# A change to a kernel

A Trainium2 kernel in raw Bass. Each change is traced through the code before it is run; then its result is given, and at the end why.

## The inputs

From the reference program:

~~~python
kernel_name = 'mk_macaron_d1_jaxref_r8_55cd96'
~~~

The reference program's inputs, by name, type and shape:

~~~text
L0_attn_x: float32 [8, 512, 128]
L0_attn_w_qkv: float32 [3072, 128]
L0_attn_w_fproj: float32 [64, 32]
L0_attn_b_fproj: float32 [64]
L0_attn_w_out: float32 [128, 1024]
L0_attn_b_out: float32 [128]
L0_ffn_gate_w: float32 [8, 128]
L0_ffn_we_gate: float32 [8, 128, 128]
L0_ffn_we_up: float32 [8, 128, 128]
L0_ffn_we_down: float32 [8, 128, 128]
L0_ffn_ws_gate: float32 [256, 128]
L0_ffn_ws_up: float32 [256, 128]
L0_ffn_ws_down: float32 [128, 256]
~~~

## The kernel

This version passes the check below. Parts that the changes do not touch are left out, as marked.

~~~python
from contextlib import ExitStack
import concourse.bass as bass
from concourse import mybir
F32 = mybir.dt.float32
F32R = mybir.dt.float32r
BF16 = mybir.dt.bfloat16
I32 = mybir.dt.int32
ALU = mybir.AluOpType
ACT = mybir.ActivationFunctionType
AX = mybir.AxisListType
P = 128
B, T, D = 8, 512, 128
TT = T // P
HEADS, DH = 16, 64
INNER = HEADS * DH
PAIRS = HEADS // 2
NF = 32
E, NSH, TOPK = 8, 2, 2
GROUPS = NSH + E
CAPACITY = -(-5 * B * T * TOPK // (4 * E))
EPS = 1e-5
QSCALE = DH ** -0.5
UNITS = 2 * TT
PARTS = 4
# ... lines 25 to 33 left out
class Steps:
    def __init__(self, eng, sem, base=0):
        self.eng, self.sem, self.base, self.n = eng, sem, base, 0
    def mark(self, ins):
        ins.then_inc(self.sem, 1)
        self.n += 1
    def wait(self):
        self.eng.wait_ge(self.sem, self.base + self.n)
# ... lines 42 to 44 left out
def macaron(nc, x, w_gate_up, w_down, gate_t, w_qk, w_v, w_out, b_out, fproj, bproj,
            rope, fourier, consts, consts_b, sel, out):
    with ExitStack() as ctx:
        def sb(name, shape, dt=F32):
            return ctx.enter_context(nc.sbuf_tensor(name, shape, dt))
        def sem(name):
            return ctx.enter_context(nc.semaphore(name))
        x_tok = sb("x_tok", [P, B, TT, D])
# ... lines 53 to 56 left out
        gate_w = sb("gate_w", [P, E])
        gate_hi = sb("gate_hi", [P, E], F32R)
        gate_lo = sb("gate_lo", [P, E], F32R)
        qk_hi = sb("qk_hi", [P, PAIRS, PARTS, P], F32R)
        qk_lo = sb("qk_lo", [P, PAIRS, PARTS, P], F32R)
        v_hi = sb("v_hi", [P, INNER], F32R)
        v_lo = sb("v_lo", [P, INNER], F32R)
        wo = sb("wo", [P, PAIRS, D])
        bo = sb("bo", [P, 1])
        rope_t = sb("rope_t", [P, 2, T])
        fenc = sb("fenc", [P, 2, T])
        ident = sb("ident", [P, P])
# ... lines 69 to 71 left out
        lower = sb("lower", [P, E, E])
        sel_b = sb("sel_b", [P, E, P], BF16)
        x_hi = sb("x_hi", [P, T], F32R)
        x_lo = sb("x_lo", [P, T], F32R)
# ... lines 76 to 85 left out
        v_all = work[:, 0:4096].rearrange("p (t n) -> p t n", t=TT)
        pt = work[:, 4096:].rearrange("p (g h k q) -> p g h k q", g=2, h=2, k=TT)
        st_qk = work[:, 0:PAIRS * PARTS * P].rearrange("p (a b n) -> p a b n", a=PAIRS, b=PARTS)
        st_v = work[:, 4096:4096 + INNER]
        st_gu = work[:, 4096 + INNER:4096 + INNER + 2 * GROUPS * P]
        prob = sb("prob", [P, NP, T])
        act_g, prod = prob[:, 0:2, :], prob[:, 2:4, :]
        comb_t = sb("comb_t", [P, T], BF16)
# ... lines 94 to 102 left out
        o_t = sb("o_t", [P, 2, T])
        q_st = sb("q_st", [P, 2, 2, T], F32R)
        k_hh = sb("k_hh", [P, 2, 2, T], F32R)
        k_ll = sb("k_ll", [P, 2, 2, T], F32R)
        hid_hi, hid_lo = k_hh[:, 0], k_ll[:, 0]
        rope_tmp = sb("rope_tmp", [P, PARTS, T])
        neg_max = sb("neg_max", [P, 2, UNITS])
        den = sb("den", [P, 2, UNITS])
        rec = sb("rec", [P, 3, UNITS])
        rec3 = sb("rec3", [P, 2, SPLIT3, 2, TT], BF16)
        rec_all = sb("rec_all", [P, T])
        st_down = work[:, 4096 + INNER + 2 * GROUPS * P:4096 + INNER + 3 * GROUPS * P]
        free = 4096 + INNER + 3 * GROUPS * P
        fourier_s, fproj_s = work[0:NF, free:free + T], work[0:NF, free + T:free + T + P]
# ... lines 117 to 122 stand in the diff
        dve_step = {ph: sem(f"dve_step_{ph}") for ph in ("setup", "f1", "att", "f2")}
        stored = sem("stored")
        q_split = sem("q_split")
        k_own_low = sem("k_own_low")
        k_far_high = sem("k_far_high")
# ... lines 128 to 136 stand in the diff
                sp.dma_start(x_tok[:, b], x[b].rearrange("(t p) d -> p t d", p=P)).then_inc(in_x, 16)
            sp.dma_start(work[:, 0:PAIRS * PARTS * P], w_qk).then_inc(in_att, 16)
# ... lines 139 to 176 stand in the diff
            if n == 0:
                for t in range(TT):
                    steps.mark(nc.vector.bn_stats(stats[:, t, :], xb(t)))
            elif n == 1:
                steps.mark(nc.vector.tensor_tensor(mv[:, :, 0], even[:, :, 1], odd[:, :, 1], ALU.add))
                steps.mark(nc.vector.tensor_tensor(mv[:, :, 1], even[:, :, 1], odd[:, :, 1], ALU.subtract))
                steps.mark(nc.vector.tensor_tensor(ve[:], even[:, :, 2], odd[:, :, 2], ALU.add))
            elif n == 2:
                steps.mark(nc.vector.tensor_scalar(mean[:], mv[:, :, 0], 0.5, None, ALU.mult))
                steps.mark(nc.vector.tensor_scalar(rs[:], ve[:], 1.0 / D, EPS, ALU.mult, ALU.add))
                steps.mark(nc.vector.tensor_tensor(nt[:, 0, :], mv[:, :, 1], mv[:, :, 1], ALU.mult))
            elif n == 3:
                steps.mark(nc.vector.scalar_tensor_tensor(ve[:], nt[:, 0, :], 0.25, rs[:], ALU.mult, ALU.add))
            elif n == 4:
                steps.mark(nc.vector.tensor_scalar(rsi[:], ve[:].bitcast(I32), 1, None, ALU.logical_shift_right))
            elif n == 5:
                steps.mark(nc.vector.tensor_scalar(rs[:].bitcast(I32), rsi[:], -1, RSQRT_MAGIC, ALU.mult, ALU.add))
            elif n < LN_STAGES - 1:
                if n % 3 == 0:
                    steps.mark(nc.vector.tensor_tensor(nt[:, 0, :], ve[:], rs[:], ALU.mult))
                    steps.mark(nc.vector.tensor_scalar(nt[:, 2, :], rs[:], -0.5, None, ALU.mult))
                elif n % 3 == 1:
                    steps.mark(nc.vector.tensor_tensor(nt[:, 1, :], nt[:, 0, :], rs[:], ALU.mult))
                else:
                    steps.mark(nc.vector.scalar_tensor_tensor(rs[:], nt[:, 1, :], -3.0, nt[:, 2, :],
                                                              ALU.add, ALU.mult))
            else:
                for t in range(TT):
                    last = nc.vector.tensor_scalar(xn[:, t, :], xb(t), mean[:, t:t + 1], rs[:, t:t + 1],
                                                   ALU.subtract, ALU.mult)
# ... lines 207 to 213 left out
        def ffn(tag, last, follow=None):
            s = {n: sem(f"{tag}_{n}") for n in (
# ... lines 216 to 219 left out
            G, U, C = (bank[0], bank[1]), (bank[2], bank[3]), (bank[4], bank[5])
            Y, M = bank[6], bank[7]
            YT = C[1]
            M_log = M[:, 0:TT * E]
            M_comb = M[0:SPLIT3 * E, 0:T // 2].bitcast(BF16)
            step_sem, route_sem = dve_step[tag], sem(f"{tag}_route_step")
            x2_hi, x2_lo = q_st[:, 0], q_st[:, 1]
            hid = work[:, 4096 + INNER:4096 + INNER + NH * T].rearrange("p (n t) -> p n t", n=NH)
# ... lines 228 to 230 left out
            NORM_EARLY_AT = {5: range(0, 1), 6: range(1, 4), 7: range(4, 7), 8: range(7, 9), 9: range(9, 11)}
            NORM_AT = {0: range(11, 13), 1: range(13, 15), 2: range(15, 16)}
            ROUTE_EARLY_AT = {6: range(0, 2), 7: range(2, 5), 8: range(5, 6), 9: range(6, 8)}
            ROUTE_AT = {0: range(8, 14), 1: range(14, 20)}
            FRONT_AT, GATE_AT, LOGITS_AT, EXP_AT, POSITIONS_AT, COMBINE_AT = 4, 6, 6, 7, 2, 3
            def groups(eng, step, end):
                for k in range(OPEN):
                    step(0, k, False, True)
                with eng.Fori(0, B - 1) as b:
# ... lines 240 to 243 left out
                for k in range(OPEN, GROUPS):
                    step(B - 1, k, True, False)
                end(B)
# ... lines 247 to 250 left out
            def of_batch(ap, b):
                return ap[:, bass.ds(b & 1, 1), :].rearrange("p a t -> p (a t)")
            def pe(pe):
                def front(b):
                    pe.wait_ge(s["xn_ready"], b + 1)
                    for t in range(TT):
                        ins = nc.tensor.transpose(M[:, t * P:(t + 1) * P], xn[:, t, :], ident[:])
                    ins.then_inc(s["xt_ps"], 1)
                def gate(b):
                    pe.wait_ge(s["x_hi_ready"], b + 1)
                    pe.wait_ge(s["x_lo_ready"], b + 1)
                    for n, (w, a) in enumerate(((gate_hi, x2_hi), (gate_hi, x2_lo), (gate_lo, x2_hi))):
                        ins = nc.tensor.matmul(M[0:E, :], w[:], of_batch(a, b), start=(n == 0), stop=(n == 2))
                    ins.then_inc(s["logits_t"], 1)
                def turn_logits(b):
                    pe.wait_ge(s["logits_copied"], b + 1)
                    for t in range(TT):
                        ins = nc.tensor.transpose(M[:, t * P:(t + 1) * P], log_t[:, t * P:(t + 1) * P], ident[:])
                    ins.then_inc(s["logits"], 1)
# ... lines 270 to 308 left out
                def project(b, k, before):
# ... lines 310 to 312 left out
                    for n, (w, a) in enumerate(((down_hi, hid_hi), (down_lo, hid_hi), (down_hi, hid_lo))):
                        ins = nc.tensor.matmul(Y[:], w[:, k, :], a[:, k % 2, :], start=(k == 0 and n == 0),
                                               stop=(k == GROUPS - 1 and n == 2))
                    ins.then_inc(s["y_ps"], 1)
                def transpose_y(b):
                    pe.wait_ge(s["y_copied"], b)
                    pe.wait_ge(s["hidden"], b * E)
                    for t in range(TT):
                        ins = nc.tensor.transpose(YT[:, t * P:(t + 1) * P], y_f[:, t * P:(t + 1) * P], ident[:])
                    ins.then_inc(s["yt_ps"], 1)
                def between(b, k, before, more):
                    if k == GATE_AT and more:
                        gate(b + 1)
# ... lines 326 to 333 left out
                def step(b, k, before, more):
# ... lines 335 to 339 left out
                    if follow and not more:
                        follow["tensor"](pe, k)
                    if more:
                        if k == FRONT_AT:
                            front(b + 1)
                        if k == LOGITS_AT:
                            turn_logits(b + 1)
                def end(b):
                    weights(b - 1, GROUPS - 2)
                    weights(b - 1, GROUPS - 1)
                    for k in range(LAG_Y):
# ... lines 351 to 364 stand in the diff
                    act.wait_ge(s["xt_ps"], b + 1)
                    nc.scalar.activation(of_batch(x2_hi, b), M[:], ACT.Copy).then_inc(s["x_hi_ready"], 1)
                def copy_logits(b):
                    act.wait_ge(s["logits_t"], b + 1)
                    nc.scalar.activation(log_t, M[:], ACT.Copy).then_inc(s["logits_copied"], 1)
                def exponentials(b):
                    act.wait_ge(s["shifted"], b + 1)
                    nc.scalar.activation(route[:, 1], route[:, 0], ACT.Exp).then_inc(s["exps"], 1)
# ... lines 373 to 377 left out
                def hidden_high(b, k, before):
# ... lines 379 to 384 left out
                    nc.scalar.activation(hid_hi[:, k % 2, :], hid[:, k % NH, :], ACT.Copy)\
                      .then_inc(s["hid_hi_ready"], 1)
                def copy_y(b):
                    act.wait_ge(s["y_ps"], b * GROUPS)
                    nc.scalar.activation(y_f, Y[:], ACT.Copy, scale=0.5).then_inc(s["y_copied"], 1)
                def step(b, k, before, more):
                    silu(b, k, before)
                    if more:
                        if k == FRONT_AT:
                            x_high(b + 1)
                        if k == EXP_AT:
                            exponentials(b + 1)
                    if before or k >= 2:
                        hidden_high(*behind(b, k, 2), before)
                    if k == 2 and before:
# ... lines 400 to 405 stand in the diff
                    hidden_high(b - 1, GROUPS - 2, True)
# ... lines 407 to 412 stand in the diff
                    act.wait_ge(q_split, B * PAIRS)
                    act.wait_ge(k_own_low, B * PAIRS)
                    act.wait_ge(k_far_high, B * PAIRS)
                groups(act, step, end)
            def dve(dve):
                big, small_t = (lambda n: route[:, n]), (lambda n: small[:, n, :])
                per_e = lambda ap: ap.unsqueeze(2).broadcast_to([P, TT, E])
                logits = M[:].rearrange("p (t c) -> p t c", t=TT)[:, :, 0:E]
                before_it = M_log.rearrange("p (t e) -> p t e", e=E)
                def x_low(b):
                    dve.wait_ge(s["x_hi_ready"], b + 1)
                    nc.vector.tensor_tensor(of_batch(x2_lo, b), M[:], of_batch(x2_hi, b),
                                            ALU.subtract).then_inc(s["x_lo_ready"], 1)
                def route_stage(n, b):
# ... lines 427 to 431 left out
                    elif n == 1:
                        tt(big(0), logits, per_e(small_t(0)), ALU.subtract).then_inc(s["shifted"], 1)
# ... lines 434 to 438 left out
                    elif n == 4:
                        routed.mark(tt(big(2), big(1), per_e(small_t(2)), ALU.mult))
# ... lines 441 to 445 left out
                    elif n == 6:
                        routed.mark(tt(pair_ge[:], pair_ge[:], lower[:].unsqueeze(1).broadcast_to([P, TT, E, E]),
                                      ALU.mult))
# ... lines 449 to 454 left out
                    elif n == 10:
                        dve.wait_ge(s["masks"], b + 1)
                        routed.mark(tt(big(4), big(2), mask_b[:], ALU.mult))
# ... lines 458 to 465 left out
                    elif n == 14:
                        routed.mark(tt(big(5), big(4), per_e(small_t(5)), ALU.mult))
                    elif n == 15:
                        dve.wait_ge(s["pos"], b + 1)
                        routed.mark(nc.vector.scalar_tensor_tensor(big(6), before_it, float(CAPACITY), big(5),
                                                                  ALU.is_lt, ALU.mult))
# ... lines 472 to 475 left out
                    elif n == 17:
                        routed.mark(tt(big(7), big(6), comb3[:, :, 0, :], ALU.subtract))
                    elif n == 18:
                        routed.mark(nc.vector.tensor_copy(comb3[:, :, 1, :], big(7)))
                    else:
                        tt(comb3[:, :, 2, :], big(7), comb3[:, :, 1, :], ALU.subtract).then_inc(s["comb_parts"], 1)
# ... lines 482 to 486 left out
                def gated(b, k, before):
# ... lines 488 to 496 left out
                    nc.vector.tensor_tensor(dst, act_g[:, k % 2, :], U[k % 2][:],
                                            ALU.mult).then_inc(s["gated"], 1)
                def weighted(b, k):
# ... lines 500 to 503 left out
                    nc.vector.tensor_tensor(hid[:, k % NH, :], prod[:, k % 2, :], C[k % 2][:],
                                            ALU.mult).then_inc(s["hidden"], 1)
                def residual(b):
                    dve.wait_ge(s["yt_ps"], b)
                    xb = x_tok[:, bass.ds(b - 1, 1), :, :].rearrange("p a t d -> p (a t d)")
                    nc.vector.tensor_tensor(xb, YT[:], xb, ALU.add).then_inc(s["x_done"], 1)
                    dve.wait_ge(s["x_done"], b)
                def norm_and_route(norms, b_norm, routes, b_route):
                    for n in range(max(len(norms), len(routes))):
                        if n < len(routes):
                            route_stage(routes[n], b_route)
                        if n < len(norms):
                            ins = norm_stage(steps, norms[n], x_tile(b_norm & (B - 1)))
                            if ins is not None:
                                ins.then_inc(s["xn_ready"], 1)
                def step(b, k, before, more):
                    if k == 3 and before:
                        residual(b)
                    gated(b, k, before)
                    if k == 0 and before:
# ... lines 524 to 529 stand in the diff
                        norm_and_route(NORM_EARLY_AT.get(k, ()), b + 2, ROUTE_EARLY_AT.get(k, ()), b + 1)
# ... lines 531 to 536 stand in the diff
                    weighted(b - 1, GROUPS - 1)
                    residual(b)
                steps, routed = Steps(dve, step_sem), Steps(dve, route_sem)
# ... lines 540 to 556 stand in the diff
                first, first_routed = steps.n, routed.n
                with dve.Fori(0, B - 1) as b:
                    steps = Steps(dve, step_sem, b * LN_STEPS + first)
                    routed = Steps(dve, route_sem, b * ROUTE_STEPS + first_routed)
                    for k in range(OPEN, GROUPS):
                        step(b, k, True, True)
                    for k in range(OPEN):
                        step(b + 1, k, True, True)
                    assert (steps.n, routed.n) == (LN_STEPS, ROUTE_STEPS), (steps.n, routed.n)
                for k in range(OPEN, GROUPS):
                    step(B - 1, k, True, False)
                end(B)
            def pool(pool):
                def hidden_low(b, k, before):
# ... lines 571 to 573 left out
                    nc.gpsimd.tensor_tensor(hid_lo[:, k % 2, :], hid[:, k % NH, :], hid_hi[:, k % 2, :],
                                            ALU.subtract).then_inc(s["hid_lo_ready"], 1)
                for k in range(2):
                    hidden_low(0, k, False)
                with pool.Fori(0, B - 1) as b:
# ... lines 579 to 582 left out
                for k in range(2, GROUPS):
                    hidden_low(B - 1, k, True)
            def sync(sp):
                if last:
                    with sp.Fori(0, B) as b:
                        sp.wait_ge(s["x_done"], b + 1)
                        sp.dma_start(out[bass.ds(b, 1)].rearrange("a (t p) d -> p (a t) d", p=P),
                                     x_tok[:, bass.ds(b, 1)].rearrange("p a t d -> p (a t) d")).then_inc(stored, 16)
                    sp.wait_ge(stored, 16 * B)
            early_steps = []
            def early_norm(dve, n):
                if n == 0:
                    early_steps.append(Steps(dve, step_sem))
                ins = norm_stage(early_steps[0], n, lambda t: x_tok[:, 0, t, :])
                if ins is not None:
                    ins.then_inc(s["xn_ready"], 1)
            return dict(tensor=pe, scalar=act, vector=dve, gpsimd=pool, sync=sync, early_norm=early_norm, x_done=s["x_done"])
        def attention():
            s = {n: sem(f"att_{n}") for n in (
# ... lines 602 to 605 left out
            S, PT = (bank[0], bank[1]), (bank[2], bank[3])
            O, R, J, Y = bank[4], bank[5], bank[6], bank[7]
            R_t = R[0:SPLIT3 * UNITS, 0:P // 2].bitcast(BF16)
            y_end = prob[:, 0, :]
            rec_t = comb_t[:, 0:P]
            step_sem, pool_step = dve_step["att"], sem("pool_step")
            ORDER = (2, 3, 0, 1)
            OWN = (slice(0, DH), slice(DH, P))
# ... lines 614 to 619 stand in the diff
            OPEN_AT = 4
            OPEN = 3
            FRONT_PAIR, FRONT_UNIT = PAIRS - 2, 4
            NORM_AT = [(j, u) for j in range(OPEN, FRONT_PAIR) for u in (1, 3, 5, 6, 7)] + [(FRONT_PAIR, 1)]
# ... lines 624 to 631 stand in the diff
                if k == EARLY_FRONT:
                    pe.wait_ge(s["xn_ready"], 1)
# ... lines 634 to 649 stand in the diff
            def early_dve(dve, k):
                if k == OPEN_AT:
                    early_steps.append(Steps(dve, step_sem))
                for n in EARLY_NORM.get(k, ()):
# ... lines 654 to 669 stand in the diff
            def pairs(eng, pair, end):
                for j in range(OPEN):
                    pair(0, j, min(j, 2), True)
                with eng.Fori(0, B - 1) as b:
                    for j in range(OPEN, PAIRS):
                        pair(b, j, 2, True)
                    for j in range(OPEN):
                        pair(b + 1, j, 2, True)
                for j in range(OPEN, PAIRS):
                    pair(B - 1, j, 2, False)
                end(B - 1)
            def unit_of(b, j, u):
                return b * (PAIRS * UNITS) + (j * UNITS + u)
            def pe(pe):
                def front(b):
                    pe.wait_ge(s["xn_ready"], b + 1)
                    for t in range(TT):
                        ins = nc.tensor.transpose(J[:, t * P:(t + 1) * P], xn[:, t, :], ident[:])
                    ins.then_inc(s["xt_ps"], 1)
                def roped(b, j, i):
                    pe.wait_ge(s["roped"], b * (PAIRS * PARTS) + (j * PARTS + i + 1))
                def project(b, j, i):
                    if i >= 2:
                        roped(b, j, i - 2)
                    for n, (w, a) in enumerate(((qk_hi, x_hi), (qk_lo, x_hi), (qk_hi, x_lo))):
# ... lines 695 to 707 stand in the diff
                    if u == 0:
                        pe.wait_ge(q_split, b * PAIRS + (j + 1))
                        pe.wait_ge(k_own_low, b * PAIRS + (j + 1))
                        pe.wait_ge(k_far_high, b * PAIRS + (j + 1))
                    if not first or u >= 2:
                        pe.wait_ge(s["probs"], unit_of(b, j, u - 1))
                    for i, k in enumerate((k_hh, k_ll)):
                        ins = nc.tensor.matmul(S[u % 2][:], q_st[:, j % 2, h, qt * P:(qt + 1) * P],
                                               k[:, j % 2, h, :], start=(i == 0), stop=(i == 1))
                    ins.then_inc(s["scores"], 1)
                def transposes(b, j, u, first=False):
# ... lines 719 to 721 left out
                    for k in range(TT):
                        ins = nc.tensor.transpose(PT[u % 2][:, k * P:(k + 1) * P],
                                                  prob[:, u % NP, k * P:(k + 1) * P], ident[:])
                    ins.then_inc(s["pt_ps"], 1)
                def apply_v(b, j, k, first=False):
# ... lines 727 to 730 left out
                    for h in range(2):
                        n = 2 * (j % PAIRS) + h
                        ins = nc.tensor.matmul(O[h * DH:(h + 1) * DH, :], v_all[:, k, n * DH:(n + 1) * DH],
# ... lines 734 to 747 left out
                def project_out(b, j):
                    pe.wait_ge(s["o_ready"], b * PAIRS + (j + 1))
                    j = j % PAIRS
                    nc.tensor.matmul(Y[:], wo[:, j, :], o_t[:, j % 2, :], start=(j == 0),
                                     stop=(j == PAIRS - 1)).then_inc(s["y_ps"], 1)
                def transpose_y(b, y):
                    pe.wait_ge(s["y_copied"], b)
                    for t in range(TT):
                        ins = nc.tensor.transpose(Y[:, t * P:(t + 1) * P], y[:, t * P:(t + 1) * P], ident[:])
                    ins.then_inc(s["yt_ps"], 1)
                def pair(b, j, before, more):
                    nxt = more or j < PAIRS - 1
                    batch_before = not (isinstance(b, int) and b == 0)
                    for u in range(UNITS):
# ... lines 762 to 771 left out
                        if (j, u) == (FRONT_PAIR, FRONT_UNIT) and more:
                            roped(b, j + 1, 2)
                            front(b + 1)
                        if j in V_PAIR and u in V_AT and (more or j != PAIRS - 1):
                            if u == V_AT[0]:
                                roped(b, j + 1, 2)
                            values(b + 1 if j == PAIRS - 1 else b, V_PAIR[j], V_AT.index(u))
# ... lines 779 to 805 left out
                    reciprocals(b, j)
                    project_out(b, j)
                    transpose_y(b + 1, y_end)
                pe.wait_ge(w_lo_ready, W_ALL)
                pe.wait_ge(s["x_lo_ready"], 1)
                for i in range(PARTS):
                    if i == 1:
                        pe.wait_ge(ffn1["x_done"], B)
# ... lines 814 to 828 stand in the diff
                    if not first or u >= NP:
                        act.wait_ge(s["pt_ps"], unit_of(b, j, u + 1 - NP))
                    nc.scalar.activation(prob[:, u % NP, :], S[u % 2][:], ACT.Exp,
                                         bias=neg_max[:, j % 2, u:u + 1],
                                         accum_out=den[:, j % 2, u:u + 1]).then_inc(s["probs"], 1)
                def move(b, j, u):
                    h, qt = divmod(u, TT)
                    act.wait_ge(s["pt_ps"], unit_of(b, j, u + 1))
                    nc.scalar.activation(pt[:, j % 2, h, :, qt * P:(qt + 1) * P],
                                         PT[u % 2][:].rearrange("p (k q) -> p k q", q=P),
                                         ACT.Copy).then_inc(s["pt_ready"], 1)
                def far_high(b, j):
                    act.wait_ge(s["added"], b * (2 * PAIRS) + (2 * j + 1))
                    for h in range(2):
                        ins = nc.scalar.activation(k_hh[FAR[h], j % 2, h, :], rope_tmp[OWN[h], 2, :], ACT.Copy)
                    ins.then_inc(k_far_high, 1)
                def copy_reciprocals(b, j):
                    act.wait_ge(s["rec_t_ps"], b * PAIRS + (j + 1))
                    nc.scalar.activation(rec_t[0:SPLIT3 * UNITS, :], R_t, ACT.Copy).then_inc(s["rec_t_ready"], 1)
                def spread_reciprocals(b, j, before):
# ... lines 849 to 851 left out
                    nc.scalar.activation(rec_all[:], R[:], ACT.Copy).then_inc(s["rec_copied"], 1)
                def copy_y(b, to):
                    act.wait_ge(s["y_ps"], b * PAIRS)
                    nc.scalar.activation(to, Y[:], ACT.Identity, bias=bo[:, 0:1]).then_inc(s["y_copied"], 1)
                def pair(b, j, before, more):
                    nxt = more or j < PAIRS - 1
                    batch_before = not (isinstance(b, int) and b == 0)
                    for u in range(UNITS):
                        exponentials(b, j, u, before == 0)
                        if j in V_PAIR and u in V_AT and (more or j != PAIRS - 1):
                            values(b + 1 if j == PAIRS - 1 else b, V_PAIR[j], V_AT.index(u))
# ... lines 863 to 875 left out
                            copy_y(b, y_t)
                def end(b):
                    j = PAIRS - 1
                    for u in range(UNITS - LAG, UNITS):
                        move(b, j, u)
                    copy_reciprocals(b, j)
                    spread_reciprocals(b, j, 2)
                    copy_y(b + 1, y_end)
# ... lines 884 to 890 stand in the diff
                    dve.wait_ge(s["x_hi_ready"], b + 1)
                    nc.vector.tensor_tensor(x_lo[:], J[:], x_hi[:], ALU.subtract).then_inc(s["x_lo_ready"], 1)
                def rope_part(b, j, i):
                    dve.wait_ge(s["qk_ps"], b * (PAIRS * PARTS) + (j * PARTS + i + 1))
                    nc.vector.tensor_tensor(rope_tmp[:, ORDER[i], :], PART_BANK[i][:], rope_t[:, ORDER[i] % 2, :],
                                            ALU.mult).then_inc(s["roped"], 1)
                def k_own_high(b, j):
                    dve.wait_ge(s["added"], b * (2 * PAIRS) + (2 * j + 1))
# ... lines 899 to 901 left out
                def k_far_low(b, j):
                    dve.wait_ge(s["own_high"], b * PAIRS + (j + 1))
                    for h in range(2):
                        steps.mark(nc.vector.tensor_tensor(k_ll[FAR[h], j % 2, h, :], rope_tmp[OWN[h], 2, :],
                                                           k_hh[OWN[h], j % 2, h, :], ALU.subtract))
# ... lines 907 to 910 left out
                def q_low(b, j):
                    steps.wait()
                    for h in range(2):
                        ins = nc.vector.tensor_tensor(q_st[FAR[h], j % 2, h, :], rope_tmp[OWN[h], 0, :],
                                                      q_st[OWN[h], j % 2, h, :], ALU.subtract)
# ... lines 916 to 920 left out
                def reciprocals(b, j, n):
# ... lines 922 to 928 left out
                    elif n == 2:
                        steps.mark(nc.vector.tensor_tensor(rec[:, 1, :], rec[:, 0, :], parts[0], ALU.subtract))
                    elif n == 3:
                        steps.mark(nc.vector.tensor_copy(parts[1], rec[:, 1, :]))
                    else:
                        nc.vector.tensor_tensor(parts[2], rec[:, 1, :], parts[1],
                                                ALU.subtract).then_inc(s["rec_ready"], 1)
                def normalise(b, j):
                    dve.wait_ge(s["o_ps"], b * PAIRS + (j + 1))
                    dve.wait_ge(s["rec_copied"], b * PAIRS + (j + 1))
                    nc.vector.tensor_tensor(o_t[:, j % 2, :], O[:], rec_all[:], ALU.mult).then_inc(s["o_ready"], 1)
                def residual(b):
                    dve.wait_ge(s["yt_ps"], b)
                    which = slice(b - 1, b) if isinstance(b, int) else bass.ds(b - 1, 1)
                    xb = x_tok[:, which, :, :].rearrange("p a t d -> p (a t d)")
                    nc.vector.tensor_tensor(xb, Y[:], xb, ALU.add).then_inc(s["x_done"], 1)
                    dve.wait_ge(s["x_done"], b)
                def pair(b, j, before, more):
                    nxt = more or j < PAIRS - 1
                    batch_before = not (isinstance(b, int) and b == 0)
                    for u in range(UNITS):
# ... lines 950 to 960 left out
                        if (j, u) == (FRONT_PAIR, FRONT_UNIT) and more:
                            x_low(b + 1)
                        if j == 2 and u == 2 and batch_before:
                            residual(b)
                        if more and (j, u) in NORM_AT:
                            ins = norm_stage(steps, NORM_AT.index((j, u)), x_tile(b + 1))
                            if ins is not None:
# ... lines 968 to 979 left out
                dve.wait_ge(w_lo_ready, W_ALL)
# ... lines 981 to 986 left out
                for j in range(OPEN):
                    pair(0, j, min(j, 2), True)
                first = steps.n
                per = LN_STEPS + (REC_STEPS - 1 + 4) * PAIRS
                with dve.Fori(0, B - 1) as b:
                    steps = Steps(dve, step_sem, b * per + first)
                    for j in range(OPEN, PAIRS):
                        pair(b, j, 2, True)
                    for j in range(OPEN):
                        pair(b + 1, j, 2, True)
                    assert steps.n == per, (steps.n, per)
                steps = Steps(dve, step_sem, (B - 1) * per + first)
                for j in range(OPEN, PAIRS):
                    pair(B - 1, j, 2, False)
                end(B - 1)
            def pool(pool):
                def rotate(g, parity):
# ... lines 1004 to 1006 left out
                    steps.link(nc.gpsimd.tensor_tensor(tmp(3), tmp(3), fenc[:, 1, :], ALU.add))
                    nc.gpsimd.tensor_tensor(tmp(2), tmp(2), tmp(3), ALU.add).then_inc(s["added"], 1)
                    pool.wait_ge(s["roped"], g * PARTS + PARTS)
                    steps.link(nc.gpsimd.tensor_tensor(tmp(1), tmp(1), fenc[:, 0, :], ALU.add))
                    nc.gpsimd.tensor_tensor(tmp(0), tmp(0), tmp(1), ALU.add).then_inc(s["added"], 1)
                    pool.wait_ge(s["added"], g * 2 + 2)
                    pool.wait_ge(s["own_high"], g + 1)
                    steps.link(nc.gpsimd.tensor_tensor(k_ll[OWN[0], parity, 0, :], tmp(2)[OWN[0]],
                                                       k_hh[OWN[0], parity, 0, :], ALU.subtract))
                    nc.gpsimd.tensor_tensor(k_ll[OWN[1], parity, 1, :], tmp(2)[OWN[1]],
                                            k_hh[OWN[1], parity, 1, :], ALU.subtract).then_inc(k_own_low, 1)
                    pool.wait_ge(k_own_low, g + 1)
                pool.wait_ge(fenc_ready, 2)
                with pool.Fori(0, B * PAIRS // 2) as two:
# ... lines 1021 to 1027 stand in the diff
        ffn1, ffn2 = ffn("f1", False, follow=att["early"]), ffn("f2", True)
        @block.sync
        def _(sp):
            setup_sync(sp)
            ffn2["sync"](sp)
        @block.scalar
        def _(act):
            setup_act(act)
            ffn1["scalar"](act)
# ... lines 1037 to 1055 left out
def kernel(L0_attn_x, L0_attn_w_qkv, L0_attn_w_fproj, L0_attn_b_fproj, L0_attn_w_out, L0_attn_b_out,
# ... lines 1057 to 1064 left out
    half = DH // 2
    turned = np.r_[2 * np.arange(half) + 1, 2 * np.arange(half)]
    qk = np.stack([wqkv[0], wqkv[0][:, turned], wqkv[1], wqkv[1][:, turned]])
    qk = qk.reshape(PARTS, PAIRS, P, D).transpose(3, 1, 0, 2)
    gate = np.concatenate([a(L0_ffn_ws_gate).reshape(NSH, P, D), a(L0_ffn_we_gate)])
# ... lines 1070 to 1072 left out
    fproj = a(L0_attn_w_fproj).T
    freqs = np.float32(10000.0) ** (-np.arange(0, DH, 2, dtype=np.float32) / np.float32(DH))
    pos = np.arange(T, dtype=np.float32)
    angles = (pos[:, None] * freqs[None, :]).astype(np.float32).astype(np.float64)
    cos = np.repeat(np.cos(angles), 2, axis=1).T
    sin = np.repeat(np.sin(angles), 2, axis=1).T * np.where(np.arange(DH) < half, -1.0, 1.0)[:, None]
# ... lines 1079 to 1082 left out
    fourier = np.concatenate([np.sin(fa), np.cos(fa)]).astype(np.float32)
    ident = np.eye(P, dtype=np.float32)
    lower = np.zeros((P, P), np.float32)
    lower[:, :E * E] = (np.arange(E)[None, :] < np.arange(E)[:, None]).reshape(-1)
    before = np.triu(np.ones((P, P), np.float32), 1)
# ... lines 1088 to 1091 left out
    arrays = {
        "x": a(L0_attn_x),
        "w_gate_up": np.concatenate([gate, up]).transpose(2, 0, 1).reshape(P, -1),
        "w_down": np.concatenate([ws_down, we_down], axis=1).reshape(P, -1),
        "gate_t": a(L0_ffn_gate_w).T,
        "w_qk": qk.reshape(P, -1),
        "w_v": wqkv[2].reshape(INNER, D).T,
        "w_out": a(L0_attn_w_out).reshape(D, PAIRS, P).transpose(2, 1, 0).reshape(P, -1),
        "b_out": a(L0_attn_b_out)[:, None],
        "fproj": np.concatenate([fproj, fproj], axis=1),
        "bproj": np.concatenate([a(L0_attn_b_fproj)] * 2)[:, None],
        "rope": rope.reshape(P, -1),
        "fourier": fourier,
        "consts": np.stack([ident, lower]),
        "consts_b": np.stack([before, ident]).astype(bf),
# ... lines 1107 to 1114 left out
    out = nc.dram_tensor("out", (B, T, D), F32, kind="ExternalOutput").ap()
# ... lines 1116 to 1118 left out
~~~

## The check

Each version is built for the chip and then run in the instruction-level simulator with its race detector on. The run must end, and the outputs must be finite and agree with the reference within bounds. A version can fail by a data race, a semaphore race, a deadlock, NaN or inf, wrong values, a read of memory that it has not written, or a refusal by the build. The simulator fills memory that was never written with NaN and refuses most reads of bytes that still belong to an earlier tile.

## Change 1, to the kernel above

~~~diff
--- before.py
+++ after.py
@@ -117,6 +117,7 @@
         bproj_s = sb("bproj_s", [P, 1])
         bank = [ctx.enter_context(nc.psum_tensor(f"bank{i}", [P, T], F32)) for i in range(8)]
         in_x, in_ffn, in_att, in_small = sem("in_x"), sem("in_ffn"), sem("in_att"), sem("in_small")
+        in_first, in_fourier, in_x0 = sem("in_first"), sem("in_fourier"), sem("in_x0")
         consts_ready = sem("consts_ready")
         w_hi_ready, w_lo_ready = sem("w_hi_ready"), sem("w_lo_ready")
         fenc_ps, fenc_ready = sem("fenc_ps"), sem("fenc_ready")
@@ -128,9 +129,7 @@
         block = ctx.enter_context(nc.Block())
         progs = {e: [] for e in ("sync", "scalar", "vector", "tensor", "gpsimd")}
         def setup_sync(sp):
-            sp.dma_start(x_tok[:, 0], x[0].rearrange("(t p) d -> p t d", p=P)).then_inc(in_x, 16)
-            sp.dma_start(gate_w[:], gate_t).then_inc(in_small, 16)
-            sp.dma_start(ident[:], consts[0]).then_inc(in_small, 16)
+            sp.dma_start(x_tok[:, 0], x[0].rearrange("(t p) d -> p t d", p=P)).then_inc(in_x0, 16)
             sp.dma_start(st_gu, w_gate_up).then_inc(in_ffn, 16)
             sp.dma_start(st_down, w_down).then_inc(in_ffn, 16)
             for b in range(1, B):
@@ -139,38 +138,45 @@
             sp.dma_start(st_v, w_v).then_inc(in_att, 16)
             sp.dma_start(wo[:].rearrange("p g d -> p (g d)"), w_out).then_inc(in_att, 16)
         def setup_act(act):
+            act.dma_start(ident[:], consts[0]).then_inc(in_first, 16)
+            act.dma_start(gate_w[:], gate_t).then_inc(in_first, 16)
+            act.dma_start(fourier_s, fourier).then_inc(in_fourier, 16)
+            act.dma_start(fproj_s, fproj).then_inc(in_fourier, 16)
+            act.dma_start(bproj_s[:], bproj).then_inc(in_fourier, 16)
             act.dma_start(before_b[:], consts_b[0]).then_inc(in_small, 16)
             act.dma_start(ident_b[:], consts_b[1]).then_inc(in_small, 16)
+            act.dma_start(lower[:].rearrange("p a b -> p (a b)"), consts[1][:, 0:E * E]).then_inc(in_small, 16)
             act.dma_start(sel_b[:].rearrange("p e m -> p (e m)"), sel).then_inc(in_small, 16)
-            act.dma_start(lower[:].rearrange("p a b -> p (a b)"), consts[1][:, 0:E * E]).then_inc(in_small, 16)
             act.dma_start(rope_t[:].rearrange("p a t -> p (a t)"), rope).then_inc(in_small, 16)
-            act.dma_start(fourier_s, fourier).then_inc(in_small, 16)
-            act.dma_start(fproj_s, fproj).then_inc(in_small, 16)
-            act.dma_start(bproj_s[:], bproj).then_inc(in_small, 16)
             act.dma_start(bo[:], b_out).then_inc(in_small, 16)
-            act.wait_ge(in_small, 11 * 16)
+            act.wait_ge(in_first, 32)
             nc.scalar.activation(gate_hi[:], gate_w[:], ACT.Copy).then_inc(w_hi_ready, 1)
+            act.wait_ge(in_fourier, 48)
+            act.wait_ge(fenc_ps, 1)
+            nc.scalar.activation(fenc[:, 1, :], bank[6][:], ACT.Identity, bias=bproj_s[:, 0:1]).then_inc(fenc_ready, 1)
+            act.wait_ge(fenc_ready, 1)
+            nc.scalar.activation(fenc[:, 0, :], fenc[:, 1, :], ACT.Copy, scale=QSCALE).then_inc(fenc_ready, 1)
+        def ffn_weights_high(act):
             act.wait_ge(in_ffn, 32)
             nc.scalar.activation(gu_hi[:].rearrange("p g n -> p (g n)"), st_gu, ACT.Copy).then_inc(w_hi_ready, 1)
             nc.scalar.activation(down_hi[:].rearrange("p g n -> p (g n)"), st_down, ACT.Copy).then_inc(w_hi_ready, 1)
-            act.wait_ge(fenc_ps, 1)
-            nc.scalar.activation(fenc[:, 1, :], bank[7][:], ACT.Identity, bias=bproj_s[:, 0:1]).then_inc(fenc_ready, 1)
-            act.wait_ge(fenc_ready, 1)
-            nc.scalar.activation(fenc[:, 0, :], fenc[:, 1, :], ACT.Copy, scale=QSCALE).then_inc(fenc_ready, 1)
         def setup_dve(dve):
             nc.vector.memset(ones_b[:], 1.0).then_inc(consts_ready, 1)
             nc.vector.memset(comb_t[:], 0.0).then_inc(consts_ready, 1)
+        def gate_low(dve):
             dve.wait_ge(w_hi_ready, 1)
             nc.vector.tensor_tensor(gate_lo[:], gate_w[:], gate_hi[:], ALU.subtract).then_inc(w_lo_ready, 1)
+        def gate_up_low(dve):
             dve.wait_ge(w_hi_ready, 2)
             nc.vector.tensor_tensor(gu_lo[:].rearrange("p g n -> p (g n)"), st_gu,
                                     gu_hi[:].rearrange("p g n -> p (g n)"), ALU.subtract).then_inc(w_lo_ready, 1)
+        def down_low(dve):
             dve.wait_ge(w_hi_ready, 3)
             nc.vector.tensor_tensor(down_lo[:].rearrange("p g n -> p (g n)"), st_down,
                                     down_hi[:].rearrange("p g n -> p (g n)"), ALU.subtract).then_inc(w_lo_ready, 1)
         def setup_pe(pe):
-            pe.wait_ge(in_small, 11 * 16)
-            nc.tensor.matmul(bank[7][:], fproj_s, fourier_s, start=True, stop=True).then_inc(fenc_ps, 1)
+            pe.wait_ge(in_fourier, 48)
+            nc.tensor.matmul(bank[6][:], fproj_s, fourier_s, start=True, stop=True).then_inc(fenc_ps, 1)
         def norm_stage(steps, n, xb):
             even, odd = stats[:, :, 0:3], stats[:, :, 3:6]
             steps.wait()
@@ -351,14 +357,20 @@
                         project(*behind(b, k, LAG_Y), True)
                     transpose_y(b)
                 if tag == "f1":
-                    pe.wait_ge(fenc_ready, 1)
+                    pe.wait_ge(in_first, 32)
+                    front(0)
+                    pe.wait_ge(w_lo_ready, 1)
+                    gate(0)
+                    turn_logits(0)
+                    pe.wait_ge(in_small, 16 * 6)
                     pe.wait_ge(consts_ready, 2)
                     pe.wait_ge(w_lo_ready, 3)
+                    pe.wait_ge(fenc_ready, 1)
                 else:
                     pe.wait_ge(att["x_done"], B)
-                front(0)
-                gate(0)
-                turn_logits(0)
+                    front(0)
+                    gate(0)
+                    turn_logits(0)
                 groups(pe, step, end)
             def act(act):
                 def x_high(b):
@@ -400,6 +412,8 @@
                         copy_y(b)
                     if more and k == GATE_AT - 1:
                         copy_logits(b + 1)
+                    if follow and k == follow["fill_at"]:
+                        follow["high"](act, b)
                     if follow and not more:
                         follow["scalar"](act, k)
                 def end(b):
@@ -407,6 +421,8 @@
                     hidden_high(b - 1, GROUPS - 1, True)
                     copy_y(b)
                 x_high(0)
+                if tag == "f1":
+                    ffn_weights_high(act)
                 copy_logits(0)
                 exponentials(0)
                 if tag == "f2":
@@ -524,6 +540,11 @@
                         weighted(b - 1, GROUPS - 1)
                     if k - 1 >= NSH:
                         weighted(b, k - 1)
+                    if k == 0 and not before:
+                        if tag == "f1":
+                            dve.wait_ge(in_x, 16 * (B - 1))
+                        for early in NORM_EARLY_AT:
+                            norm_and_route(NORM_EARLY_AT[early], 1, (), 0)
                     if more:
                         if k == FRONT_AT:
                             x_low(b + 1)
@@ -531,6 +552,8 @@
                         norm_and_route(NORM_AT.get(k, ()), b + 1, ROUTE_AT.get(k, ()), b)
                     if k == COMBINE_AT - 1:
                         combine_ready(b, before)
+                    if follow and k == follow["fill_at"]:
+                        follow["low"](dve, b)
                     if follow and not more:
                         follow["vector"](dve, k)
                 def end(b):
@@ -540,17 +563,22 @@
                 routed.mark(nc.vector.memset(count[:], 0.0))
                 routed.mark(nc.vector.memset(count_b[:], 0.0))
                 if tag == "f1":
-                    dve.wait_ge(in_x, 16)
+                    dve.wait_ge(in_x0, 16)
                     layer_norm(steps, lambda t: x_tok[:, 0, t, :]).then_inc(s["xn_ready"], 1)
+                    gate_low(dve)
+                    x_low(0)
+                    gate_up_low(dve)
+                    route_stage(0, 0)
+                    route_stage(1, 0)
+                    down_low(dve)
+                    dve.wait_ge(in_small, 16 * 6)
+                    dve.wait_ge(w_lo_ready, 3)
                 else:
                     steps.n = LN_STEPS
-                x_low(0)
-                if tag == "f1":
-                    dve.wait_ge(in_x, 16 * B)
-                    dve.wait_ge(w_lo_ready, 3)
-                for k in NORM_EARLY_AT:
-                    norm_and_route(NORM_EARLY_AT[k], 1, (), 0)
-                for k in ROUTE_EARLY_AT:
+                    x_low(0)
+                    route_stage(0, 0)
+                    route_stage(1, 0)
+                for k in (7, 8, 9):
                     norm_and_route((), 1, ROUTE_EARLY_AT[k], 0)
                 for k in range(OPEN):
                     step(0, k, False, True)
@@ -614,6 +642,7 @@
             FAR = (slice(DH, P), slice(0, DH))
             PARTS_AT = {0: (0,), 1: (1,), 2: (2, 3)}
             PART_BANK = (J, R, J, R)
+            V_BANK = (Y, O, PT[0], PT[1])
             PV_AT = {3: 0, 4: 1, 5: 2, 7: 3}
             V_AT = (3, 4, 5, 6)
             V_PAIR = {PAIRS - 1: 0, 2: 1}
@@ -624,8 +653,8 @@
             REC_STEPS = 5
             nothing = lambda b, j: None
             W_ALL = 3 + PAIRS + 2
-            CHUNKS = {4 + i: ((2 * i, 2 * i + 1) if 2 * i < PAIRS + 2 else ()) for i in range(6)}
-            EARLY_NORM = {4: range(0, 6), 5: range(6, 11), 6: range(11, 15), 7: range(15, 16)}
+            FILL_AT = 5
+            EARLY_NORM = {4: range(0, 4), 5: range(4, 7), 6: range(7, 11), 7: range(11, 16)}
             EARLY_FRONT = 8
             early_steps = []
             def early_pe(pe, k):
@@ -634,16 +663,22 @@
                     for t in range(TT):
                         ins = nc.tensor.transpose(Y[:, t * P:(t + 1) * P], xn[:, t, :], ident[:])
                     ins.then_inc(s["xt_ps"], 1)
+            def qk_high(act, b):
+                act.wait_ge(in_att, 48)
+                pair = bass.ds(b, 1)
+                nc.scalar.activation(qk_hi[:, pair, 2:4], st_qk[:, pair, 2:4], ACT.Copy)
+                nc.scalar.activation(qk_hi[:, pair, 0:2], st_qk[:, pair, 0:2], ACT.Copy,
+                                     scale=QSCALE).then_inc(w_hi_ready, 1)
+            def qk_low(dve, b):
+                dve.wait_ge(w_hi_ready, b + 4)
+                pair = bass.ds(b, 1)
+                nc.vector.tensor_tensor(qk_lo[:, pair, 2:4], st_qk[:, pair, 2:4], qk_hi[:, pair, 2:4], ALU.subtract)
+                nc.vector.scalar_tensor_tensor(qk_lo[:, pair, 0:2], st_qk[:, pair, 0:2], QSCALE,
+                                               qk_hi[:, pair, 0:2], ALU.mult, ALU.subtract).then_inc(w_lo_ready, 1)
             def early_act(act, k):
-                act.wait_ge(in_att, 48)
-                for c in CHUNKS[k]:
-                    if c < PAIRS:
-                        nc.scalar.activation(qk_hi[:, c, 2:4], st_qk[:, c, 2:4], ACT.Copy).then_inc(w_hi_ready, 1)
-                        nc.scalar.activation(qk_hi[:, c, 0:2], st_qk[:, c, 0:2], ACT.Copy,
-                                             scale=QSCALE).then_inc(w_hi_ready, 1)
-                    else:
-                        cols = slice((c - PAIRS) * T, (c - PAIRS + 1) * T)
-                        nc.scalar.activation(v_hi[:, cols], st_v[:, cols], ACT.Copy).then_inc(w_hi_ready, 2)
+                if k in (FILL_AT + 1, FILL_AT + 2):
+                    cols = slice((k - FILL_AT - 1) * T, (k - FILL_AT) * T)
+                    nc.scalar.activation(v_hi[:, cols], st_v[:, cols], ACT.Copy).then_inc(w_hi_ready, 1)
                 if k == EARLY_FRONT:
                     act.wait_ge(s["xt_ps"], 1)
                     nc.scalar.activation(x_hi[:], Y[:], ACT.Copy).then_inc(s["x_hi_ready"], 1)
@@ -654,16 +689,11 @@
                     ins = norm_stage(early_steps[0], n, lambda t: x_tok[:, 0, t, :])
                     if ins is not None:
                         ins.then_inc(s["xn_ready"], 1)
-                for c in CHUNKS[k]:
-                    dve.wait_ge(w_hi_ready, 3 + 2 * (c + 1))
-                    if c < PAIRS:
-                        nc.vector.tensor_tensor(qk_lo[:, c, 2:4], st_qk[:, c, 2:4], qk_hi[:, c, 2:4], ALU.subtract)
-                        nc.vector.scalar_tensor_tensor(qk_lo[:, c, 0:2], st_qk[:, c, 0:2], QSCALE, qk_hi[:, c, 0:2],
-                                                       ALU.mult, ALU.subtract).then_inc(w_lo_ready, 1)
-                    else:
-                        cols = slice((c - PAIRS) * T, (c - PAIRS + 1) * T)
-                        nc.vector.tensor_tensor(v_lo[:, cols], st_v[:, cols], v_hi[:, cols],
-                                                ALU.subtract).then_inc(w_lo_ready, 1)
+                if k in (FILL_AT + 1, FILL_AT + 2):
+                    cols = slice((k - FILL_AT - 1) * T, (k - FILL_AT) * T)
+                    dve.wait_ge(w_hi_ready, 3 + PAIRS + k - FILL_AT)
+                    nc.vector.tensor_tensor(v_lo[:, cols], st_v[:, cols], v_hi[:, cols],
+                                            ALU.subtract).then_inc(w_lo_ready, 1)
                 if k == EARLY_FRONT:
                     dve.wait_ge(s["x_hi_ready"], 1)
                     nc.vector.tensor_tensor(x_lo[:], Y[:], x_hi[:], ALU.subtract).then_inc(s["x_lo_ready"], 1)
@@ -695,13 +725,13 @@
                         ins = nc.tensor.matmul(PART_BANK[i][:], w[:, j % PAIRS, ORDER[i], :], a[:],
                                                start=(n == 0), stop=(n == 2))
                     ins.then_inc(s["qk_ps"], 1)
-                def values(b, half, t):
-                    if t:
+                def values(b, half, t, to=J):
+                    if t and to is J:
                         pe.wait_ge(s["v_ready"], b * (2 * TT) + (half * TT + t))
                     cols = slice(half * T, (half + 1) * T)
                     tok = slice(t * P, (t + 1) * P)
                     for n, (a, w) in enumerate(((x_hi, v_hi), (x_lo, v_hi), (x_hi, v_lo))):
-                        ins = nc.tensor.matmul(J[:], a[:, tok], w[:, cols], start=(n == 0), stop=(n == 2))
+                        ins = nc.tensor.matmul(to[:], a[:, tok], w[:, cols], start=(n == 0), stop=(n == 2))
                     ins.then_inc(s["v_ps"], 1)
                 def scores(b, j, u, first):
                     h, qt = divmod(u, TT)
@@ -814,15 +844,15 @@
                     project(0, 0, i)
                 roped(0, 0, 2)
                 for t in range(TT):
-                    values(0, 0, t)
+                    values(0, 0, t, V_BANK[t])
                 pairs(pe, pair, end)
             def act(act):
                 def x_high(b):
                     act.wait_ge(s["xt_ps"], b + 1)
                     nc.scalar.activation(x_hi[:], J[:], ACT.Copy).then_inc(s["x_hi_ready"], 1)
-                def values(b, half, t):
+                def values(b, half, t, of=J):
                     act.wait_ge(s["v_ps"], b * (2 * TT) + (half * TT + t + 1))
-                    nc.scalar.activation(v_all[:, t, half * T:(half + 1) * T], J[:], ACT.Copy)\
+                    nc.scalar.activation(v_all[:, t, half * T:(half + 1) * T], of[:], ACT.Copy)\
                       .then_inc(s["v_ready"], 1)
                 def exponentials(b, j, u, first):
                     act.wait_ge(s["maxes"], unit_of(b, j, u + 1))
@@ -884,7 +914,7 @@
                 act.wait_ge(w_lo_ready, W_ALL)
                 far_high(0, 0)
                 for t in range(TT):
-                    values(0, 0, t)
+                    values(0, 0, t, V_BANK[t])
                 pairs(act, pair, end)
             def dve(dve):
                 def x_low(b):
@@ -1021,7 +1051,8 @@
                     rotate(two * 2, 0)
                     rotate(two * 2 + 1, 1)
             return dict(tensor=pe, scalar=act, vector=dve, gpsimd=pool, x_done=s["x_done"],
-                        early=dict(tensor=early_pe, scalar=early_act, vector=early_dve))
+                        early=dict(tensor=early_pe, scalar=early_act, vector=early_dve, fill_at=FILL_AT,
+                                   high=qk_high, low=qk_low))
         def x_tile(b):
             return lambda t: x_tok[:, bass.ds(b, 1), t, :].rearrange("p a d -> p (a d)")
         att = attention()
~~~

### Trace

1. Hunks in diff order.
- New semaphores `in_first`, `in_fourier`, `in_x0`.
- `setup_sync`: batch 0 goes to `in_x0`; `ident` and `gate_w` leave this queue.
- `setup_act`: three DMA groups (2, 3 and 6 loads); the `fenc` projection is read from bank 6; the weight splits become `ffn_weights_high`, `gate_low`, `gate_up_low`, `down_low`.
- `setup_pe`: writes bank 6 on `in_fourier`.
- f1 PE, act and DVE prologues reordered; the early norm of batch 1 moves into `step` at k=0 without `before`.
- `follow["high"]`/`["low"]` run at k=5 of every batch; `CHUNKS` is gone; the v split is at k=6 and 7.
- The first `values` calls go to `V_BANK` = banks 7, 4, 2, 3.

2. Do the DMA counts match the waits? `in_first`: `ident`, `gate_w`, 2*16 = 32. `in_fourier`: `fourier_s`, `fproj_s`, `bproj_s`, 48. `in_small`: `before_b`, `ident_b`, `lower`, `sel_b`, `rope_t`, `bo`, 96 = 16*6. `in_x`: b=1..7, 112 = 16*(B-1). `in_x0`: 16. `in_att` and `in_ffn` are unchanged at 48 and 32. Every wait takes the whole total, so no partial DMA completion can satisfy it; the Trainium skill's DMA page warns exactly about intermediate counts.

3. Who covers each loaded buffer? `ident`: PE waits `in_first` 32 before `front(0)`. `gate_w`: act waits 32; DVE reads it after `w_hi_ready` 1, which act posts after that wait. `sel_b`, `before_b`, `ident_b`: PE waits 96 before `groups`. `lower`, `rope_t`: DVE waits 96 before route stage 2 onward. `bo` is read by act, which no longer waits on `in_small`. Its reads are in attention's `copy_y`, behind `act.wait_ge(s["y_ps"], b * PAIRS)`; PE posts `y_ps` long after its own wait of 96. The order is carried through PE, so `bo` has landed.

4. Can the f1 prologue deadlock? Act: `gate_hi` (w_hi 1), `fenc_ps` 1 from a PE matmul that needs only `in_fourier`, the two `fenc` writes, then `x_high(0)`. DVE: `in_x0`, the norm posts `xn_ready` 1, then `gate_low` (w_lo 1), then `x_low(0)` on `x_hi_ready`. PE: `front(0)`, then w_lo 1, then `gate(0)` on both x parts. Act: w_hi 2 and 3, then `copy_logits(0)`. DVE: `gate_up_low` on w_hi 2, then route stages 0 and 1, which need `turn_logits(0)`; PE issues that before its w_lo 3 wait. DVE then does `down_low` and posts w_lo 3. Act's `exponentials(0)` needs `shifted` from stage 1, already posted. The chain runs to the end.

5. Bank 6 is now `Y` of the FFN. Can the first `project` overwrite the projection before act reads it? PE waits `fenc_ready` 1 before `groups`, and that increment sits on the activation reading bank 6. The prologue's transposes and gate use bank 7 only. No same-bank overlap arises there.

6. Does staging memory get overwritten early? `hid` begins at 4096+1024 = 5120, over `st_gu`. DVE's own `gate_up_low` reads it, and DVE waits w_lo 3 before `step(0, 0)`. Act's reads precede w_hi 3. `fourier_s` starts at 5120+3840 = 8960; `NH` is not printed, but any `hid` write there follows a `gated` that consumes later PE results, so the fourier matmul is complete.

7. Moved norm and route. The k=0 insertion runs stages 0 to 10 for batch 1, after `in_x` 112. None is the last stage, so `xn` is untouched. `steps` is still marked before `first = steps.n` is taken. Route stages 0 and 1 plus keys 7, 8, 9 cover 0..7, as `ROUTE_EARLY_AT` did. The in-loop asserts see no added marks, because `qk_low` marks nothing.

8. The split of qk. Every batch has one k=5 step, so `pair` takes 0..7 = PAIRS. Act posts one per batch: batch 0 gives w_hi 4, batch 3 gives 7, batch 7 gives 11. DVE waits `b + 4`: 4, 7, 11. At k=6 of the last batch v gives 12, and DVE waits 3+8+6-5 = 12; at k=7, 13. `w_lo_ready` ends at 3+8+2 = 13 = `W_ALL`. The first activation of each pair has no increment, but ScalarE's queue is strict FIFO and the second posts on completion.

9. Are those operands legal? `st_qk[:, pair, 2:4]` and `qk_hi[:, pair, 2:4]` are both [128, 1, 2, 128], SBUF, from partition 0, so shapes agree. Dynamic slices of views already occur in `of_batch`. With an integer b the same `bass.ds` form occurs in the FFN's `residual`. `st_qk` at columns 0..4095 is not shared with `hid`.

10. Does the k=5 exchange form a cycle? Before `qk_high`, act's step 5 blocks in `copy_logits(b+1)`, which needs `gate(b+1)` at PE k=6. That gate needs `x_low(b+1)`, done by DVE at k=4. DVE at k=5 blocks in `qk_low` only after `gated(b, 5)` and `weighted(b, 4)`. PE's k=6 tiles reuse G[0] and U[0], freed by silu and `gated` of k=4. `between` tests the gate first. The middle of PE's `step` is left out, yet anything it could need from DVE up to `weighted(b, 4)` is already issued. Nothing printed makes PE need DVE's k=6, so act is released and then DVE. In the last batch `more` is false and `copy_logits` drops out.

11. New banks for the first values. PE writes bank 7 only after `x_lo_ready` 1, the last reader of the early front. Banks 4, 2, 3 belonged to C[0] and U; PE waits `ffn1["x_done"]` B at i=1, after all DVE reads. Four separate banks need no `v_ready` between them. Next use: `transposes` to PT waits are left out, but its input `prob` comes from act's `exponentials`, issued after the four `values` reads on a FIFO engine; O follows PT copies, and Y comes later still. Act uses the same `V_BANK[t]` on the same v_ps counts 1..4.

12. J after this: `roped(0, 0, 2)` is waited before the values, so the next projection into bank 6 finds its last reader done. `values(0, 1, t)` returns to J and waits `v_ready` 5, 6, 7 for t=1..3, which act still posts.

13. Early norm is redistributed over k=4..7, still 0..15 in order, with the `Steps` object created at k=4; `EARLY_FRONT` at 8 waits `xn_ready`. `in_att` is no longer waited in `early_act`, but act waited it in `qk_high` earlier, and DVE follows act through `w_hi_ready`.

14. Weighing: no fault was met. The riskiest new access is the write of `values(0, 0, t)` into PT[0], PT[1], O and Y, closed by `pe.wait_ge(ffn1["x_done"], B)` before and the `probs` chain after. The remaining risk is the left-out PE step lines against the k=5 handshake. The forecast is a pass.

Verdict before the run: it passes the check (chance of passing: 83 in 100).

### Result

The version passed the check.

## Why change 1 passed

A near version failed with a semaphore race:

~~~text
SemaphoreRace: DVE (I-1565) waits for semaphore $100 in_x >= 16, which can be met by SP (I-52) (incremented it to 16) and also by SP (I-56) (incremented it to 48): on hardware the wait may pass after either.
~~~

From that version to this one:

~~~diff
--- before.py
+++ after.py
@@ -118,5 +118,5 @@
         bank = [ctx.enter_context(nc.psum_tensor(f"bank{i}", [P, T], F32)) for i in range(8)]
         in_x, in_ffn, in_att, in_small = sem("in_x"), sem("in_ffn"), sem("in_att"), sem("in_small")
-        in_first, in_fourier = sem("in_first"), sem("in_fourier")
+        in_first, in_fourier, in_x0 = sem("in_first"), sem("in_fourier"), sem("in_x0")
         consts_ready = sem("consts_ready")
         w_hi_ready, w_lo_ready = sem("w_hi_ready"), sem("w_lo_ready")
@@ -130,5 +130,5 @@
         progs = {e: [] for e in ("sync", "scalar", "vector", "tensor", "gpsimd")}
         def setup_sync(sp):
-            sp.dma_start(x_tok[:, 0], x[0].rearrange("(t p) d -> p t d", p=P)).then_inc(in_x, 16)
+            sp.dma_start(x_tok[:, 0], x[0].rearrange("(t p) d -> p t d", p=P)).then_inc(in_x0, 16)
             sp.dma_start(st_gu, w_gate_up).then_inc(in_ffn, 16)
             sp.dma_start(st_down, w_down).then_inc(in_ffn, 16)
@@ -543,5 +543,5 @@
                     if k == 0 and not before:
                         if tag == "f1":
-                            dve.wait_ge(in_x, 16 * B)
+                            dve.wait_ge(in_x, 16 * (B - 1))
                         for early in NORM_EARLY_AT:
                             norm_and_route(NORM_EARLY_AT[early], 1, (), 0)
@@ -564,5 +564,5 @@
                 routed.mark(nc.vector.memset(count_b[:], 0.0))
                 if tag == "f1":
-                    dve.wait_ge(in_x, 16)
+                    dve.wait_ge(in_x0, 16)
                     layer_norm(steps, lambda t: x_tok[:, 0, t, :]).then_inc(s["xn_ready"], 1)
                     gate_low(dve)
~~~

The easiest place to break was the first norm's wait on batch 0. DVE starts on `x_tok[:, 0]` while the seven loads of the other batches may still be in flight on the same queue. The near version counted all eight on `in_x` and waited `dve.wait_ge(in_x, 16)`. Its message says that this wait can be met by SP (I-52) and also by SP (I-56): a value of 16 does not say which load landed. The Trainium skill's DMA page states the rule: completion is not FIFO per issuing engine, and with two DMAs in flight on one semaphore a partial count can pass before the earlier one has landed.

The passing version gives batch 0 its own semaphore, `.then_inc(in_x0, 16)` with `dve.wait_ge(in_x0, 16)`. The remaining seven loads are waited as a total, `dve.wait_ge(in_x, 16 * (B - 1))`, 112, which only all of them can reach.

In the kernel before the change the same shared `dve.wait_ge(in_x, 16)` stood and passed. There `setup_dve` held DVE on `w_hi_ready` 3, which act posts after `in_ffn` 32, before that wait. No printed message shows what kept it clean.

On a chip. No chip run of this version is shown, and a pass in the simulator leaves that open.

The trace in hindsight. The forecast was right. Step 2 decided it: every DMA wait takes a whole total, with `in_x0` 16 and `in_x` 112; it also cited the warning about intermediate counts. Step 14 ranked another access as riskiest, the bank writes, though the near version broke at the batch 0 wait.

Recounted: 32, 48, 96, 112, `w_hi_ready` 4 to 11 then 12 and 13, `W_ALL` 13 all hold.

Step 6 left `NH` open, step 10 PE's `step` lines and step 11 the PT waits; these rested on left-out lines, and the pass settles them for the simulator.

To carry over. When a change lets a reader start after the first of several DMAs on one queue, with no earlier wait that puts the reader behind a later load of that queue, check that this DMA has a semaphore of its own, and that every wait on a shared one takes the full total, unless each increment that the wait does not count is ordered after the wait or after the increments that it counts.
